# A change to a kernel

A Trainium2 kernel in raw Bass. Each change is traced through the code before it is run; then its result is given, and at the end why.

## The inputs

From the reference program:

~~~python
kernel_name = 'mk_conv_attn_hybrid_d2_conv_nchw256_r2_8e67aa'
~~~

The reference program's inputs, by name, type and shape:

~~~text
x: float32 [2, 128, 32, 32]
L0_conv_gn_weight: float32 [128]
L0_conv_gn_bias: float32 [128]
L0_conv_qkv_weight: float32 [384, 128]
L0_conv_out_weight: float32 [128, 128]
L0_conv_out_bias: float32 [128]
L1_attn_Wk: float32 [128, 128]
L1_attn_bk: float32 [128]
L1_attn_Wq: float32 [128, 128]
L1_attn_bq: float32 [128]
L1_attn_Wv: float32 [128, 128]
L1_attn_bv: float32 [128]
L1_attn_Wr: float32 [128, 128]
L1_attn_br: float32 [128]
L1_ffn_Wr: float32 [128, 8]
L1_ffn_br: float32 [8]
L1_ffn_ln_g: float32 [8, 128]
L1_ffn_ln_b: float32 [8, 128]
L1_ffn_W1: float32 [8, 128, 512]
L1_ffn_b1: float32 [8, 512]
L1_ffn_W2: float32 [8, 512, 128]
L1_ffn_b2: float32 [8, 128]
~~~

## The kernel

This version passes the check below. Parts that the changes do not touch are left out, as marked.

~~~python
import concourse.bass as bass
from concourse import mybir
from contextlib import ExitStack
from math import sqrt
def build_program(nc, x, gn_weight, gn_bias, qkv_weight, out_weight, out_bias, Wk, bk, Wq, bq, Wv, bv, Wr, br,
                  router_w, router_b, ln_g, ln_b, W1, b1, W2, b2, out):
    f32, f32r = mybir.dt.float32, mybir.dt.float32r
    i32, u32 = mybir.dt.int32, mybir.dt.uint32
    ALU, ACT, AX = mybir.AluOpType, mybir.ActivationFunctionType, mybir.AxisListType.X
    B, C, H_, W_ = x.shape
    L = H_ * W_
    P = 128
    J = L // P
    HALF = 512
    HEADS0, HD = 4, 32
    PAIRS = HEADS0 // 2
    UNITS = B * PAIRS
    QT, KT = L // P, L // P
    STEPS = 2 * KT
    SCORE_SCALE = 1.0 / sqrt(C)
    HEADS1, HK = 8, 16
    E, D, HID = W1.shape
# ... lines 23 to 31 stand in the diff
    with ctx:
        base = nc.sbuf_base
        room = [0]
        ctx.enter_context(nc.sbuf_tensor("slab", [P, 208 * 1024 - 512], mybir.dt.uint8))
        start = (base + 31) // 32 * 32
        def at(name, shape, dt, offset):
            size = 4
            for n in shape[1:]:
                size *= n
            return nc.alloc_sbuf_tensor_at(name, list(shape), dt, offset=start + offset), offset + size
        def sb(name, shape, dt=f32):
            t, end = at(name, shape, dt, room[0])
            room[0] = (end + 31) // 32 * 32
            return t
        def sem(name):
            return ctx.enter_context(nc.semaphore(name))
        w1 = sb("w1", [P, E, HID])
        bias1 = sb("bias1", [P, E, HID])
        w2 = sb("w2", [P, E, HC, D])
        bias2 = sb("bias2", [P, E, D])
        wT = sb("wT", [P, 8, P])
        vcol = sb("vcol", [P, 5 + 2 * E])
# ... lines 54 to 56 left out
        ident = sb("ident", [P, P])
        ones = sb("ones", [P, P])
# ... lines 59 to 67 left out
        t2 = sb("t2", [P, B, J, P])
# ... lines 69 to 72 left out
        wrow = attn[:, 0, :].rearrange("p (j c) -> p j c", j=8)
# ... lines 74 to 78 left out
        Qs = sb("Qs", [P, B, HEADS0, L], f32r)
        Ks = sb("Ks", [P, B, HEADS0, L], f32r)
# ... lines 81 to 90 left out
        XR, o = at("XR", [P, 2, P], f32, stack_at)
        XTT, o = at("XTT", [P, 2, P], f32, o)
        H1, o = at("H1", [P, 2, HID], f32, o)
# ... lines 94 to 101 stand in the diff
        gtmp = sb("gtmp", [P, B, 4])
        ve = sb("ve", [P, 2 + 3 * B, J])
# ... lines 104 to 113 stand in the diff
        qst = sb("qst", [P, J, HEADS1, 3])
        lg = sb("lg", [P, J, E])
# ... lines 116 to 119 left out
        wts = sb("wts", [P, B, J, 2])
# ... lines 121 to 126 left out
        tab = sb("tab", [1, B, TILES], i32)
        assert start + room[0] <= nc.sbuf_usable_end
        ps = ctx.enter_context(nc.psum_tensor("ps", [P, 8 * HALF], f32))
        def bank(i, n=1):
            return ps[:, i * HALF:(i + n) * HALF]
        ld_x = [sem(f"ld_x{b}") for b in range(B)]
# ... lines 133 to 142 stand in the diff
        dve_chain, pool_chain, act_chain = sem("dve_chain"), sem("pool_chain"), sem("act_chain")
# ... lines 144 to 150 stand in the diff
        qkv_ready, hi_ready, qk_split, v_sb = sem("qkv_ready"), sem("hi_ready"), sem("qk_split"), sem("v_sb")
        slot_ready, slot_used = sem("slot_ready"), sem("slot_used")
        mhl_ready, mrow_ready = sem("mhl_ready"), sem("mrow_ready")
        st_ready, exp_done, pv_done, o_used = sem("st_ready"), sem("exp_done"), sem("pv_done"), sem("o_used")
        proj_ready, t_sb, F_ready = sem("proj_ready"), sem("t_sb"), sem("F_ready")
        keys_ready, kneg_ready, ek_ready = sem("keys_ready"), sem("kneg_ready"), sem("ek_ready")
        qv_ready, qv_sb = sem("qv_ready"), sem("qv_sb")
        ekT_ready, ekT_sb = sem("ekT_ready"), sem("ekT_sb")
        qsub_ready, qexp_ready, qn_ready = sem("qsub_ready"), sem("qexp_ready"), sem("qn_ready")
        ctx_ready, ct_sb, m1_ready, m1_sb = sem("ctx_ready"), sem("ct_sb"), sem("m1_ready"), sem("m1_sb")
        qT_ready, qT_sb, att_ready, n2_ready = sem("qT_ready"), sem("qT_sb"), sem("att_ready"), sem("n2_ready")
        n2T_ready, n2T_sb, lg_ready = sem("n2T_ready"), sem("n2T_sb"), sem("lg_ready")
        lsub_ready, lexp_ready = sem("lsub_ready"), sem("lexp_ready")
        mask_ready, cum_ready, slots_ready, tab_ready = sem("mask_ready"), sem("cum_ready"), sem("slots_ready"), sem("tab_ready")
        x2_ready = sem("x2_ready")
        xT_ready, xT_sb, h_ready, h_sb = sem("xT_ready"), sem("xT_sb"), sem("h_ready"), sem("h_sb")
        g_ready, gT_ready, gT_sb = sem("g_ready"), sem("gT_ready"), sem("gT_sb")
        y_ready, y_sb = sem("y_ready"), sem("y_sb")
        mix_ready, outT_ready, out_sb = sem("mix_ready"), sem("outT_ready"), sem("out_sb")
        def head(u, hd):
            return 2 * (u % PAIRS) + hd
# ... lines 172 to 183 stand in the diff
                for s in range(LOOP_FROM, LOOP_FROM + 2):
                    step(s, turn)
            for s in range(LOOP_TO, LAST):
                step(s, 0)
        def is_tile(t):
            return 0 <= t < TILES
        block = ctx.enter_context(nc.Block())
# ... lines 191 to 199 stand in the diff
                rows += 1
# ... lines 201 to 210 stand in the diff
                sp.wait_ge(qk_split, 2 * b + 2)
                for hd in range(2):
                    n = head(u, hd)
                    rows = slice(n * HD, (n + 1) * HD)
                    for st, parts in ((Qs, (q_hi, q_hi, q_lo)), (Ks, (k_hi, k_lo, k_hi))):
# ... lines 216 to 238 stand in the diff
                    t = s + 2 * turn
                    if is_tile(s):
                        p = parity(b, s)
# ... lines 242 to 264 stand in the diff
            def link(ins):
                chain[0] += 1
                ins.then_inc(pool_chain, 1)
                pool.wait_ge(pool_chain, chain[0])
# ... lines 269 to 281 left out
            def rsqrt(i):
                n = 1 if i < B else J
                pool.wait_ge(var_ready, i + 1)
                nc.gpsimd.tensor_tensor(rstd[:, i, 0:n], ve[:, i, 0:n], minus_half[:, 0:n], ALU.pow).then_inc(rstd_ready, 1)
# ... lines 286 to 304 left out
            def scatter(b):
                pool.wait_ge(slots_ready, b + 1)
                pool.wait_ge(x2_ready, b + 1)
                for j in range(J):
                    for w in range(2):
                        pool.indirect_dma_start(xs[b][:, :], bass.IndirectOffsetOnAxis(ap=slots[:, b, w, j:j + 1], axis=0),
                                                X2[:, b, j, :], None).then_inc(scattered[b], 16)
# ... lines 312 to 340 stand in the diff
                                 ACT.Copy).then_inc(wT_sb, 1)
            def split(b):
# ... lines 343 to 346 left out
                nc.scalar.activation(q_hi[:, :], bank(4, 2), ACT.Copy, scale=SCORE_SCALE).then_inc(hi_ready, 1)
                act.wait_ge(qkv_ready, 3 * b + 2)
                nc.scalar.activation(k_hi[:, :], bank(6, 2), ACT.Copy).then_inc(hi_ready, 1)
                act.wait_ge(qkv_ready, 3 * b + 3)
                nc.scalar.activation(vT[:, b, :, :].rearrange("p t c -> p (t c)"), bank(2, 2), ACT.Copy).then_inc(v_sb, 1)
            def exps(u, step):
                s = u * STEPS + step
                act.wait_ge(st_ready, s + 1)
                if s >= 3:
                    act.wait_ge(pv_done, s - 2)
                nc.scalar.activation(probs[:, s % 3, :], bank(2 + 2 * (s % 2), 2), ACT.Exp).then_inc(exp_done, 1)
# ... lines 358 to 364 left out
            def a_keyT(b):
                act.wait_ge(ekT_ready, b + 1)
                nc.scalar.activation(xn[:, 1, :], bank(0, 2), ACT.Copy).then_inc(ekT_sb, 1)
            def a_query_exp(b):
# ... lines 369 to 371 left out
            def a_queryT(b):
                act.wait_ge(qT_ready, b + 1)
                nc.scalar.activation(QT_sb[:, :], bank(0, 2), ACT.Copy).then_inc(qT_sb, 1)
            def a_tokenT(b):
                act.wait_ge(n2T_ready, b + 1)
                nc.scalar.activation(QT_sb[:, :], bank(0, 2), ACT.Copy).then_inc(n2T_sb, 1)
# ... lines 378 to 392 stand in the diff
                    if is_tile(s):
                        p = parity(b, s)
                        act.wait_ge(h_sb, n + 1)
                        if TILES * b + s >= 2:
                            act.wait_ge(gT_ready, n - 1)
                        nc.scalar.activation(G[:, p, :], H1[:, p, :], ACT.Gelu).then_inc(g_ready, 1)
                    if is_tile(s - 1):
                        p = parity(b, s - 1)
# ... lines 401 to 417 stand in the diff
            pe.wait_ge(ld_vec, 16 * 7)
            n = 5 + 2 * E
            nc.tensor.transpose(ps[:, 2 * HALF:2 * HALF + n], vrow, ident[0:n, 0:n]).then_inc(vcol_ready, 1)
            pe.wait_ge(ld_wqkv, 16 * HEADS0)
            pe.wait_ge(ld_w, 16 * 5)
# ... lines 423 to 425 left out
            def group_stats(b):
                for i in range(2):
# ... lines 428 to 431 left out
                    src = gmv[:, b, 0:1] if i == 0 else gtmp[:, b, 1:2]
                    nc.tensor.matmul(ps[:, HALF + 2 * b + i:HALF + 2 * b + i + 1], gmat[:, :], src,
                                     start=True, stop=True).then_inc(gn_out, 1)
            def qkv(b):
# ... lines 436 to 446 left out
                    pe.wait_ge(v_sb, b)
                for t in range(KT):
# ... lines 449 to 478 stand in the diff
                    pe.wait_ge(v_sb, B)
                    pe.wait_ge(qk_split, 2 * B)
                    pe.wait_ge(ones_in, 16)
                for hd in range(2):
                    n = head(u, hd)
                    last = nc.tensor.matmul(bank(2 + 2 * (s % 2) + hd), Ks[0:STACK, b, n, kt * P:(kt + 1) * P],
                                            Qs[0:STACK, b, n, qh * HALF:(qh + 1) * HALF], start=True, stop=True)
                last.then_inc(st_ready, 1)
            def values(u, step):
                s = u * STEPS + step
                b, qh, kt = u // PAIRS, step // KT, step % KT
                o = 2 * u + qh
                pe.wait_ge(exp_done, s + 1)
                if kt == 0 and o >= 2:
                    pe.wait_ge(o_used, o - 1)
                for i in range(4):
                    n = head(u, i % 2)
                    w = vT[:, b, kt, n * HD:(n + 1) * HD] if i < 2 else ones[:, 0:HD]
                    last = nc.tensor.matmul(bank(6 + o % 2)[i * HD:(i + 1) * HD, :], w,
                                            probs[:, s % 3, (i % 2) * HALF:(i % 2 + 1) * HALF],
                                            start=kt == 0, stop=kt == KT - 1)
                last.then_inc(pv_done, 1)
            def t_project(b):
                pe.wait_ge(o_used, 4 * b + 4)
                pe.wait_ge(resid_ready, b + 1)
# ... lines 504 to 510 stand in the diff
                    last = nc.tensor.matmul(o, X[:, b, j::J], ident[:, :], start=False, stop=True)
                last.then_inc(proj_ready, 1)
            def t_keys(b):
# ... lines 514 to 518 left out
            def t_query_value(b):
# ... lines 520 to 550 left out
            def t_tokenT(b):
# ... lines 552 to 555 left out
            def t_logits(b):
# ... lines 557 to 561 left out
            def t_counts(b):
                pe.wait_ge(mask_ready, b + 1)
                m = mask[:, :, :].rearrange("p e j -> p (e j)")
# ... lines 565 to 658 stand in the diff
            def link(ins):
                chain[0] += 1
                ins.then_inc(dve_chain, 1)
                dve.wait_ge(dve_chain, chain[0])
            dve.wait_ge(vcol_ready, 1)
            nc.vector.tensor_copy(vcol[:, :], ps[:, 2 * HALF:2 * HALF + 5 + 2 * E]).then_inc(vcol_sb, 1)
# ... lines 665 to 689 left out
            def split(b):
                dve.wait_ge(hi_ready, 2 * b + 1)
                nc.vector.scalar_tensor_tensor(q_lo[:, :], bank(4, 2), SCORE_SCALE, q_hi[:, :].bitcast(f32), ALU.mult,
# ... lines 693 to 702 stand in the diff
                dve.wait_ge(slot_used, g)
                link(nc.vector.tensor_reduce(negm[:, :, :], pm[:, :, :, :], AX, ALU.max, negate=True))
                link(nc.vector.tensor_copy(mhl[:, :, 0, :], negm[:, :, :]))
# ... lines 706 to 716 stand in the diff
                dve.wait_ge(pv_done, u * STEPS + (qh + 1) * KT)
                if o:
                    dve.wait_ge(o_used, o)
                link(nc.vector.reciprocal(rec[:, :], bank(6 + o % 2)[64:128, :]))
                nc.vector.tensor_tensor(attn[64 * pair:64 * pair + 64, b, qh * HALF:(qh + 1) * HALF],
                                        bank(6 + o % 2)[0:64, :], rec[:, :], ALU.mult).then_inc(o_used, 1)
# ... lines 723 to 760 left out
            def v_context(b):
                dve.wait_ge(ctx_ready, b + 1)
                nc.vector.tensor_tensor(CT, ps[:, 0:P], bmask[:, :], ALU.mult).then_inc(ct_sb, 1)
# ... lines 764 to 766 left out
                nc.vector.tensor_scalar_mul(M1, ps[:, HALF:HALF + P], ksum[:, 1:2]).then_inc(m1_sb, 1)
            def v_attend(b):
                dve.wait_ge(att_ready, b + 1)
                t = t2[:, b, :, :].rearrange("p j c -> p (j c)")
                link(nc.vector.scalar_tensor_tensor(t, bank(0, 2), br_c, t, ALU.add, ALU.add))
# ... lines 772 to 778 stand in the diff
                def spread(i):
                    return lst2[:, :, i].unsqueeze(2).broadcast_to([P, J, E])
# ... lines 781 to 797 left out
                for w in range(2):
                    last = nc.vector.tensor_tensor(hot[:, w, :, :], iota_e[:, :].unsqueeze(2).broadcast_to([P, E, J]),
# ... lines 800 to 805 stand in the diff
                                                  seg[:, :, :].rearrange("p e j -> p (e j)"),
                                                  tot.rearrange("p e j -> p (e j)"), 0.0, ALU.mult, ALU.add))
# ... lines 808 to 820 left out
                nc.vector.tensor_copy(slots[:, b, :, :], slotf[:, :, :]).then_inc(slots_ready, 1)
                link(nc.vector.tensor_tensor(cmp, t_iota[:, :, :],
# ... lines 823 to 868 stand in the diff
                    n = TILES * b + s + 2 * turn
# ... lines 870 to 913 stand in the diff
_OUT = ((2, 128, 32, 32), 'float32')
# ... lines 915 to 930 left out
~~~

## The check

Each version is built for the chip and then run in the instruction-level simulator with its race detector on. The run must end, and the outputs must be finite and agree with the reference within bounds. A version can fail by a data race, a semaphore race, a deadlock, NaN or inf, wrong values, a read of memory that it has not written, or a refusal by the build. The simulator fills memory that was never written with NaN and refuses most reads of bytes that still belong to an earlier tile. The race detector takes semaphore waits and drains, with what follows from them, as order. Queue order serves between TensorE's matmuls and transposes, except in the row-tile case below; on another engine it does not order a compute instruction's write after an earlier compute instruction's read, whatever the distance. It also counts as data races, when nothing orders them, two engines on one PSUM bank and 32-partition quadrant, reads included; two matmuls from different row tiles of one tiling mode into one bank and quadrant; and two Pool instructions in which different Q7 cores both read or both write the same 16 partitions, the cores being counted from each operand's start partition. A wait on an engine's compute instruction covers its earlier compute instructions. Most reads of SBUF or PSUM bytes last written under another tensor's name are refused, padding included.

## Change 1, to the kernel above

~~~diff
--- before.py
+++ after.py
@@ -23,9 +23,13 @@
     HC = HID // P
     TILES = (2 * L + E * (P - 1)) // P
     EPS = 1e-5
+    STORE_LAG = 5
+    GROUPS = J // 2
     SPLIT = 3 * HD
     STACK = SPLIT + 2
-    RING = 2 * 2 * QT + 1
+    QH = QT // 2
+    RING = 2 * 2 * QH + 1
+    SLOTS = 2 * UNITS * RING
     xs = [nc.dram_tensor(f"expert_in_{b}", (TILES * P, D), f32).ap() for b in range(B)]
     ys = [nc.dram_tensor(f"expert_out_{b}", (TILES * P, D), f32).ap() for b in range(B)]
     ctx = ExitStack()
@@ -94,8 +98,8 @@
         G, o = at("G", [P, 2, HID], f32, o)
         GT, o = at("GT", [P, 2, HC, P], f32, o)
         Y, o = at("Y", [P, 2, D], f32, o)
-        YG, o = at("YG", [P, 2 * J, D], f32, o)
-        OUT, o = at("OUT", [P, L], f32, o)
+        YG, o = at("YG", [P, B, 2 * J, D], f32, o)
+        OUT, o = at("OUT", [P, B, L], f32, o)
         assert o <= stack_at + 2 * B * HEADS0 * L * 4
         gst = sb("gst", [P, B, 2, 6])
         gmv = sb("gmv", [P, B, 2])
@@ -104,10 +108,10 @@
         rstd = sb("rstd", [P, 2 + 3 * B, J])
         lst = sb("lst", [P, J, 6])
         lmv = sb("lmv", [P, J, 2])
-        pm = sb("pm", [P, 2, QT, 2])
-        negm = sb("negm", [P, 2, QT])
-        mhl = sb("mhl", [P, 2, 2, QT], f32r)
-        mrow = sb("mrow", [4 * QT, P], f32r)
+        pm = sb("pm", [P, 2, QH, 2])
+        negm = sb("negm", [P, 2, QH])
+        mhl = sb("mhl", [P, 2, 2, QH], f32r)
+        mrow = sb("mrow", [4 * QH, P], f32r)
         rec = sb("rec", [64, HALF])
         kneg = sb("kneg", [P, 2])
         ksum = sb("ksum", [P, 2])
@@ -133,10 +137,10 @@
         ld_wqkv, ld_w, ld_vec, ld_rows = sem("ld_wqkv"), sem("ld_w"), sem("ld_vec"), sem("ld_rows")
         ld_w1, ld_b1, ld_w2, ld_b2 = sem("ld_w1"), sem("ld_b1"), sem("ld_w2"), sem("ld_b2")
         stack_in = [sem(f"stack_in{u}") for u in range(UNITS)]
-        mrow_in = [sem(f"mrow_in{u}") for u in range(UNITS)]
+        mrow_in = [sem(f"mrow_in{u}_{h}") for u in range(UNITS) for h in range(2)]
         ones_in, xs_zeroed = sem("ones_in"), sem("xs_zeroed")
         scattered = [sem(f"scattered{b}") for b in range(B)]
-        gathered = [sem(f"gathered{b}") for b in range(B)]
+        gathered = [[sem(f"gathered{b}_{g}") for g in range(J // 2)] for b in range(B)]
         x_in = [sem("x_in_even"), sem("x_in_odd")]
         y_out = [sem("y_out_even"), sem("y_out_odd")]
         stored = sem("stored")
@@ -144,7 +148,7 @@
         ident_ready, consts_ready = sem("ident_ready"), sem("consts_ready")
         wT_ready, wT_sb = sem("wT_ready"), sem("wT_sb")
         vcol_ready, vcol_sb = sem("vcol_ready"), sem("vcol_sb")
-        bias_ready, bias_done, w1_scaled = sem("bias_ready"), sem("bias_done"), sem("w1_scaled")
+        bias_done, bias_added, w1_scaled = sem("bias_done"), sem("bias_added"), sem("w1_scaled")
         gn_in, gn_out = sem("gn_in"), sem("gn_out")
         var_ready, rstd_ready = sem("var_ready"), sem("rstd_ready")
         xn_ready, resid_ready = sem("xn_ready"), sem("resid_ready")
@@ -172,12 +176,25 @@
         LOOP_FROM, TURNS = 4, (TILES - 5) // 2
         LOOP_TO = LOOP_FROM + 2 * TURNS
         LAST = TILES + 2
+        def slots_by(s):
+            return min(SLOTS, RING + -(-(SLOTS - RING) * s // (2 * STEPS)))
+        BIAS_AT = {2 * STEPS + i: (2 * i, 2 * i + 1) for i in range(E // 2)}
+        LAYER1_AT = {2 * STEPS + 4: "project", 42: "keys", 44: "query_value", 47: "keyT", 49: "context",
+                     51: "queryT", 53: "attend", 61: "tokenT", 63: "logits"}
+        LAYER1_AT_TILE = {0: "project", 3: "keys", 5: "query_value", 7: "keyT", 9: "context", 11: "queryT",
+                          12: "attend", 17: "tokenT", 19: "logits", 21: "counts"}
         def parity(b, t):
             return (TILES * b + t) % 2
         def earlier(b, t, p):
             n = TILES * b + t
             return (n + 1 - p) // 2
-        def expert_steps(engine, b, step):
+        def expert_steps(engine, b, step, layer1):
+            if b == 0:
+                for s in range(LAST):
+                    step(s, 0)
+                    for part in layer1.get(LAYER1_AT_TILE.get(s), []):
+                        part(1)
+                return
             for s in range(LOOP_FROM):
                 step(s, 0)
             with engine.Fori(0, TURNS) as turn:
@@ -191,9 +208,6 @@
         @block.sync
         def _(sp):
             sp.dma_start(X[:, 0, :], x[0].rearrange("c h w -> c (h w)")).then_inc(ld_x[0], 16)
-            for n in range(HEADS0):
-                src = qkv_weight[n * SPLIT:(n + 1) * SPLIT, :].rearrange("(s i) c -> i s c", s=3)
-                sp.dma_start(wrow[n * HD:(n + 1) * HD, 0:3, :], src).then_inc(ld_wqkv, 16)
             rows = 0
             for v in (gn_weight, gn_bias, out_bias, bk, br):
                 sp.dma_start(vrow[rows:rows + 1, :], v.rearrange("(a c) -> a c", a=1)).then_inc(ld_vec, 16)
@@ -201,10 +215,10 @@
             for v in (ln_g, ln_b):
                 sp.dma_start(vrow[rows:rows + E, :], v).then_inc(ld_vec, 16)
                 rows += E
-            for n, w in enumerate((out_weight, Wq, Wv, Wk, Wr)):
-                sp.dma_start(wrow[:, 3 + n, :], w).then_inc(ld_w, 16)
             sp.dma_start(X[:, 1, :], x[1].rearrange("c h w -> c (h w)")).then_inc(ld_x[1], 16)
-            sp.dma_start(w1[:, :, :], W1.rearrange("e d h -> d e h")).then_inc(ld_w1, 16)
+            sp.wait_ge(consts_ready, 1)
+            sp.dma_start(Ks[SPLIT:STACK, :, :, :].bitcast(f32).rearrange("s b n (t q) -> s (b n t) q", q=P),
+                         ones[:, :]).then_inc(ones_in, 16)
             def stacks(u):
                 b = u // PAIRS
                 sp.wait_ge(hi_ready, 2 * b + 2)
@@ -216,23 +230,29 @@
                         for r, part in enumerate(parts):
                             sp.dma_start(st[r * HD:(r + 1) * HD, b, n, :].bitcast(f32),
                                          part[rows, :].bitcast(f32)).then_inc(stack_in[u], 16)
-            def max_rows(u):
-                b = u // PAIRS
-                sp.wait_ge(mrow_ready, u + 1)
+            def max_rows(u, qh):
+                b, k = u // PAIRS, 2 * u + qh
+                sp.wait_ge(mrow_ready, k + 1)
                 for hd in range(2):
-                    sp.dma_start(Qs[SPLIT:STACK, b, head(u, hd), :].bitcast(f32).rearrange("s (t q) -> s t q", t=QT),
-                                 mrow[hd * 2 * QT:(hd + 1) * 2 * QT, :].bitcast(f32)).then_inc(mrow_in[u], 16)
-            sp.wait_ge(consts_ready, 1)
-            sp.dma_start(Ks[SPLIT:STACK, :, :, :].bitcast(f32).rearrange("s b n (t q) -> s (b n t) q", q=P),
-                         ones[:, :]).then_inc(ones_in, 16)
+                    dst = Qs[SPLIT:STACK, b, head(u, hd), qh * HALF:(qh + 1) * HALF]
+                    sp.dma_start(dst.bitcast(f32).rearrange("s (t q) -> s t q", t=QH),
+                                 mrow[hd * 2 * QH:(hd + 1) * 2 * QH, :].bitcast(f32)).then_inc(mrow_in[k], 16)
             stacks(0)
             stacks(1)
+            max_rows(0, 0)
             stacks(2)
             stacks(3)
+            sp.dma_start(w1[:, :, :], W1.rearrange("e d h -> d e h")).then_inc(ld_w1, 16)
+            max_rows(0, 1)
+            sp.dma_start(bias1[:, :, :].rearrange("p e h -> p (e h)"),
+                         b1.rearrange("(a e) h -> a (e h)", a=1).broadcast_to([P, E * HID])).then_inc(ld_b1, 16)
+            max_rows(1, 0)
             for e in range(E):
                 sp.dma_start(w2[:, e, :, :], W2[e].rearrange("(c p) d -> p c d", p=P)).then_inc(ld_w2, 16)
-            for u in range(UNITS):
-                max_rows(u)
+            sp.dma_start(bias2[:, :, :].rearrange("p e h -> p (e h)"),
+                         b2.rearrange("(a e) h -> a (e h)", a=1).broadcast_to([P, E * D])).then_inc(ld_b2, 16)
+            for k in range(3, 2 * UNITS):
+                max_rows(k // 2, k % 2)
             def expert_io(b):
                 sp.wait_ge(scattered[b], 16 * 2 * J)
                 def step(s, turn):
@@ -242,23 +262,24 @@
                         if TILES * b + s >= 2:
                             sp.wait_ge(xT_ready, TILES * b - 1 + t)
                         sp.dma_start(XR[:, p, :], xs[b][bass.ts(t, P), :]).then_inc(x_in[p], 16)
-                    if is_tile(s - 3):
-                        p = parity(b, s - 3)
-                        sp.wait_ge(y_sb, TILES * b + t - 2)
-                        sp.dma_start(ys[b][bass.ts(t - 3, P), :], Y[:, p, :]).then_inc(y_out[p], 16)
-                for s in range(3):
+                    if is_tile(s - STORE_LAG):
+                        p = parity(b, s - STORE_LAG)
+                        sp.wait_ge(y_sb, TILES * b + t - STORE_LAG + 1)
+                        sp.dma_start(ys[b][bass.ts(t - STORE_LAG, P), :], Y[:, p, :]).then_inc(y_out[p], 16)
+                turns = (TILES - STORE_LAG) // 2
+                for s in range(STORE_LAG):
                     step(s, 0)
-                with sp.Fori(0, (TILES - 3) // 2) as turn:
-                    for s in (3, 4):
+                with sp.Fori(0, turns) as turn:
+                    for s in range(STORE_LAG, STORE_LAG + 2):
                         step(s, turn)
-                for s in range(3 + 2 * ((TILES - 3) // 2), TILES + 3):
+                for s in range(STORE_LAG + 2 * turns, TILES + STORE_LAG):
                     step(s, 0)
             for b in range(B):
                 expert_io(b)
             for b in range(B):
-                sp.wait_ge(out_sb, b + 1)
-                sp.dma_start(out[b].rearrange("c h w -> c (h w)"), OUT[:, :]).then_inc(stored, 16)
-                sp.wait_ge(stored, 16 * (b + 1))
+                sp.wait_ge(out_sb, GROUPS * (b + 1))
+                sp.dma_start(out[b].rearrange("c h w -> c (h w)"), OUT[:, b, :]).then_inc(stored, 16)
+            sp.wait_ge(stored, 16 * B)
         @block.gpsimd
         def _(pool):
             chain = [0]
@@ -312,29 +333,35 @@
             def gather(b):
                 for p in range(2):
                     pool.wait_ge(y_out[p], 16 * earlier(b, TILES, p))
-                if b:
-                    pool.wait_ge(mix_ready, b)
                 for j in range(J):
                     for w in range(2):
-                        pool.indirect_dma_start(YG[:, 2 * j + w, :], None, ys[b][:, :],
+                        pool.indirect_dma_start(YG[:, b, 2 * j + w, :], None, ys[b][:, :],
                                                 bass.IndirectOffsetOnAxis(ap=slots[:, b, w, j:j + 1], axis=0)
-                                                ).then_inc(gathered[b], 16)
-            for b in range(B):
-                for i in range(3):
-                    rsqrt(B + 3 * b + i)
-                scatter(b)
+                                                ).then_inc(gathered[b][j // 2], 16)
+            pool.wait_ge(bias_done, E)
+            for e in range(E):
+                last = nc.gpsimd.tensor_scalar(w1[:, e, :], w1[:, e, :], vcol[:, 5 + e:6 + e], None, ALU.mult)
+            last.then_inc(w1_scaled, 1)
+            pool.wait_ge(w1_scaled, 1)
+            for i in range(3):
+                rsqrt(B + i)
+            scatter(0)
+            for i in range(3):
+                rsqrt(B + 3 + i)
+            scatter(1)
             for b in range(B):
                 gather(b)
         @block.scalar
         def _(act):
+            for n in range(HEADS0):
+                src = qkv_weight[n * SPLIT:(n + 1) * SPLIT, :].rearrange("(s i) c -> i s c", s=3)
+                act.dma_start(wrow[n * HD:(n + 1) * HD, 0:3, :], src).then_inc(ld_wqkv, 16)
+            for n, w in enumerate((out_weight, Wq, Wv, Wk, Wr)):
+                act.dma_start(wrow[:, 3 + n, :], w).then_inc(ld_w, 16)
             act.dma_start(bqv[:, 0, :], bq.rearrange("(a c) -> a c", a=1).broadcast_to([P, P])).then_inc(ld_rows, 16)
             act.dma_start(bqv[:, 1, :], bv.rearrange("(a c) -> a c", a=1).broadcast_to([P, P])).then_inc(ld_rows, 16)
             act.dma_start(rb[:, :], router_b.rearrange("(a c) -> a c", a=1).broadcast_to([P, E])).then_inc(ld_rows, 16)
             act.dma_start(rw[:, :], router_w).then_inc(ld_rows, 16)
-            act.dma_start(bias1[:, :, :].rearrange("p e h -> p (e h)"),
-                          b1.rearrange("(a e) h -> a (e h)", a=1).broadcast_to([P, E * HID])).then_inc(ld_b1, 16)
-            act.dma_start(bias2[:, :, :].rearrange("p e h -> p (e h)"),
-                          b2.rearrange("(a e) h -> a (e h)", a=1).broadcast_to([P, E * D])).then_inc(ld_b2, 16)
             act.wait_ge(wT_ready, 1)
             nc.scalar.activation(wT[:, 0:4, :], ps[:, 0:4 * P].rearrange("p (j c) -> p j c", j=4), ACT.Copy)
             nc.scalar.activation(wT[:, 4:8, :], ps[:, 4 * P:8 * P].rearrange("p (j c) -> p j c", j=4),
@@ -378,15 +405,15 @@
             def a_route(b):
                 act.wait_ge(lsub_ready, b + 1)
                 nc.scalar.activation(lg[:, :, :], lg[:, :, :], ACT.Exp).then_inc(lexp_ready, 1)
-            layer1 = [a_tokens, a_key_exp, a_keyT, a_query_exp, a_queryT, a_tokenT, a_route]
+            layer1 = {"project": [a_tokens], "keys": [a_key_exp], "keyT": [a_keyT, a_query_exp], "queryT": [a_queryT],
+                      "tokenT": [a_tokenT], "logits": [a_route]}
             split(0)
             split(1)
-            for u in range(UNITS):
-                for step in range(STEPS):
-                    exps(u, step)
-            for b in range(B):
-                for part in layer1:
-                    part(b)
+            for s in range(UNITS * STEPS):
+                exps(s // STEPS, s % STEPS)
+                if s in LAYER1_AT:
+                    for part in layer1.get(LAYER1_AT[s], []):
+                        part(0)
             def experts(b):
                 def step(s, turn):
                     n = TILES * b + s + 2 * turn
@@ -401,17 +428,19 @@
                         act.wait_ge(gT_ready, n)
                         if TILES * b + s >= 3:
                             act.wait_ge(y_ready, n - 2)
-                        nc.scalar.activation(GT[:, p, :, :].rearrange("p c t -> p (c t)"), bank(3 + p),
+                        nc.scalar.activation(GT[:, p, :, :].rearrange("p c t -> p (c t)"), bank(4 + p),
                                              ACT.Copy).then_inc(gT_sb, 1)
-                expert_steps(act, b, step)
+                expert_steps(act, b, step, layer1)
             for b in range(B):
                 experts(b)
             for b in range(B):
-                act.wait_ge(outT_ready, b + 1)
-                if b:
-                    act.wait_ge(stored, 16 * b)
-                v = OUT[:, :].rearrange("c (d j) -> c d j", j=J)
-                nc.scalar.activation(v, ps[:, 0:L].rearrange("c (j d) -> c d j", j=J), ACT.Copy).then_inc(out_sb, 1)
+                v = OUT[:, b, :].rearrange("c (d j) -> c d j", j=J)
+                for g in range(GROUPS):
+                    k = GROUPS * b + g
+                    act.wait_ge(outT_ready, k + 1)
+                    nc.scalar.activation(v[:, :, 2 * g:2 * g + 2],
+                                         bank(k % 2)[:, 0:2 * P].rearrange("c (j d) -> c d j", j=2),
+                                         ACT.Copy).then_inc(out_sb, 1)
         @block.tensor
         def _(pe):
             pe.wait_ge(ident_ready, 1)
@@ -449,30 +478,31 @@
                     last = nc.tensor.matmul(ps[:, 2 * HALF + t * P:2 * HALF + (t + 1) * P],
                                             xn[:, b, t * P:(t + 1) * P], wT[:, 2, :], start=True, stop=True)
                 last.then_inc(qkv_ready, 1)
-            def max_slot(u, i):
-                g = u * RING + i
+            def max_slot(g):
+                k, i = g // RING, g % RING
+                u, qh = k // 2, k % 2
                 b = u // PAIRS
-                if i == 0:
+                if i == 0 and qh == 0:
                     pe.wait_ge(stack_in[u], 16 * 12)
                 if g >= 2:
                     pe.wait_ge(slot_used, g - 1)
                 elif g == 1:
                     pe.wait_ge(var_ready, B)
                 if i < RING - 1:
-                    hd, t, h = i // (2 * QT), (i // 2) % QT, i % 2
+                    hd, t, h = i // (2 * QH), QH * qh + (i // 2) % QH, i % 2
                     n = head(u, hd)
                     last = nc.tensor.matmul(bank(g % 2), Qs[0:SPLIT, b, n, t * P:(t + 1) * P],
                                             Ks[0:SPLIT, b, n, h * HALF:(h + 1) * HALF], start=True, stop=True)
                 else:
-                    pe.wait_ge(mhl_ready, u + 1)
-                    last = nc.tensor.transpose(ps[0:4 * QT, (g % 2) * HALF:(g % 2) * HALF + P],
+                    pe.wait_ge(mhl_ready, k + 1)
+                    last = nc.tensor.transpose(ps[0:4 * QH, (g % 2) * HALF:(g % 2) * HALF + P],
                                                mhl[:, :, :, :].bitcast(f32).rearrange("p h s t -> p (h s t)"), ident[:, :])
                 last.then_inc(slot_ready, 1)
             def scores(u, step):
                 s = u * STEPS + step
                 b, qh, kt = u // PAIRS, step // KT, step % KT
-                if step == 0:
-                    pe.wait_ge(mrow_in[u], 16 * 2)
+                if kt == 0:
+                    pe.wait_ge(mrow_in[2 * u + qh], 16 * 2)
                 if s >= 2:
                     pe.wait_ge(exp_done, s - 1)
                 else:
@@ -504,7 +534,7 @@
                 if b:
                     pe.wait_ge(slots_ready, b)
                 else:
-                    pe.wait_ge(slot_used, UNITS * RING)
+                    pe.wait_ge(bias_added, E)
                 for j in range(J):
                     o = ps[:, j * P:(j + 1) * P]
                     nc.tensor.matmul(o, attn[:, b, j::J], wT[:, 3, :], start=True, stop=False)
@@ -565,94 +595,101 @@
                 nc.tensor.matmul(ps[:, HALF:HALF + E * J], upper[:, :], m, start=True, stop=True)
                 nc.tensor.matmul(ps[:, HALF + E * J:HALF + 2 * E * J], ones[:, :], m, start=True,
                                  stop=True).then_inc(cum_ready, 1)
-            layer1 = [t_project, t_keys, t_query_value, t_keyT, t_context, t_queryT, t_attend, t_tokenT, t_logits, t_counts]
-            def expert_bias():
-                pe.wait_ge(ld_w1, 16)
-                for e in range(E):
-                    pe.wait_ge(bias_ready, e + 1)
-                    nc.tensor.matmul(bank(e % 2 + 6), H1[:, e % 2, 0:P], w1[:, e, :], start=True,
-                                     stop=True).then_inc(bias_done, 1)
+            layer1 = {"project": [t_project], "keys": [t_keys], "query_value": [t_query_value], "keyT": [t_keyT],
+                      "context": [t_context], "queryT": [t_queryT], "attend": [t_attend], "tokenT": [t_tokenT],
+                      "logits": [t_logits], "counts": [t_counts]}
+            def expert_bias(e):
+                if e == 0:
+                    pe.wait_ge(ld_w1, 16)
+                    pe.wait_ge(slot_used, SLOTS)
+                if e >= 2:
+                    pe.wait_ge(bias_added, e - 1)
+                nc.tensor.matmul(bank(e % 2), vcol[:, 5 + E + e:6 + E + e].broadcast_to([P, P]), w1[:, e, :], start=True,
+                                 stop=True).then_inc(bias_done, 1)
             group_stats(0)
             qkv(0)
             group_stats(1)
             qkv(1)
-            for i in range(RING):
-                max_slot(0, i)
-            for u in range(UNITS):
-                scores(u, 0)
-                for step in range(STEPS):
-                    if step + 1 < STEPS:
-                        scores(u, step + 1)
-                    if u + 1 < UNITS:
-                        for i in range(2 * step, 2 * step + 2):
-                            max_slot(u + 1, i)
-                    values(u, step)
-                if u + 1 < UNITS:
-                    max_slot(u + 1, RING - 1)
-            for b in range(B):
-                pe.wait_ge(consts_ready, 2)
-                if b == 0:
-                    pe.wait_ge(ld_rows, 16 * 4)
-                for part in layer1:
-                    part(b)
-            pe.wait_ge(o_used, 2 * UNITS)
-            expert_bias()
+            for g in range(slots_by(0)):
+                max_slot(g)
+            scores(0, 0)
+            for s in range(UNITS * STEPS):
+                if s + 1 < UNITS * STEPS:
+                    scores((s + 1) // STEPS, (s + 1) % STEPS)
+                for g in range(slots_by(s), slots_by(s + 1)):
+                    max_slot(g)
+                for e in BIAS_AT.get(s, ()):
+                    expert_bias(e)
+                if s in LAYER1_AT:
+                    if s == min(LAYER1_AT):
+                        pe.wait_ge(consts_ready, 2)
+                        pe.wait_ge(ld_rows, 16 * 4)
+                    for part in layer1[LAYER1_AT[s]]:
+                        part(0)
+                values(s // STEPS, s % STEPS)
+            t_counts(0)
             def experts(b):
                 def x_transpose(s, turn):
                     p = parity(b, s)
                     n = TILES * b + s + 2 * turn
                     pe.wait_ge(x_in[p], 16 * (earlier(b, s, p) + 1 + turn))
                     if b == 0 and s == 0:
-                        pe.wait_ge(slots_ready, B)
-                    if TILES * b + s >= 2:
-                        pe.wait_ge(xT_sb, n - 1)
-                    nc.tensor.transpose(ps[:, p * P:(p + 1) * P], XR[:, p, :], ident[:, :]).then_inc(xT_ready, 1)
+                        pe.wait_ge(o_used, 2 * UNITS)
+                    if s >= 4:
+                        pe.wait_ge(y_sb, n - 3)
+                    elif b and s < 2:
+                        pe.wait_ge(y_sb, n - 1)
+                    nc.tensor.transpose(bank(6 + p)[:, P:2 * P], XR[:, p, :], ident[:, :]).then_inc(xT_ready, 1)
+                expert_of = {}
+                def load_expert(s, turn):
+                    if s not in expert_of or not isinstance(turn, int):
+                        expert_of[s] = pe.value_load(tab[0:1, b, bass.ds(s + 2 * turn, 1)], min_val=0, max_val=E - 1)
+                    return expert_of[s]
                 def step(s, turn):
                     n = TILES * b + s + 2 * turn
                     if s == 0:
                         x_transpose(0, 0)
                     if is_tile(s):
                         p = parity(b, s)
-                        e = pe.value_load(tab[0:1, b, bass.ds(s + 2 * turn, 1)], min_val=0, max_val=E - 1)
+                        e = load_expert(s, turn)
                         pe.wait_ge(xT_sb, n + 1)
-                        if TILES * b + s >= 2:
-                            pe.wait_ge(h_sb, n - 1)
-                        nc.tensor.matmul(bank(1 + p), XTT[:, p, :], w1[:, e, :], start=True, stop=True).then_inc(h_ready, 1)
+                        nc.tensor.matmul(bank(2 + p), XTT[:, p, :], w1[:, e, :], start=True, stop=True).then_inc(h_ready, 1)
                     if is_tile(s - 1):
                         p = parity(b, s - 1)
                         pe.wait_ge(g_ready, n)
-                        if TILES * b + s >= 3:
-                            pe.wait_ge(gT_sb, n - 2)
                         for c in range(HC):
-                            last = nc.tensor.transpose(ps[:, (3 + p) * HALF + c * P:(3 + p) * HALF + (c + 1) * P],
-                                                       G[:, p, c * P:(c + 1) * P], ident[:, :])
+                            last = nc.tensor.transpose(bank(4 + p)[:, c * P:(c + 1) * P], G[:, p, c * P:(c + 1) * P],
+                                                       ident[:, :])
                         last.then_inc(gT_ready, 1)
                     if is_tile(s + 1):
                         x_transpose(s + 1, turn)
                     if is_tile(s - 2):
                         p = parity(b, s - 2)
-                        e = pe.value_load(tab[0:1, b, bass.ds(s - 2 + 2 * turn, 1)], min_val=0, max_val=E - 1)
+                        e = load_expert(s - 2, turn)
                         pe.wait_ge(gT_sb, n - 1)
-                        if TILES * b + s >= 4:
+                        if s >= TILES:
                             pe.wait_ge(y_sb, n - 3)
                         for c in range(HC):
-                            last = nc.tensor.matmul(ps[:, (5 + p) * HALF:(5 + p) * HALF + D], GT[:, p, c, :],
-                                                    w2[:, e, c, :], start=c == 0, stop=c == HC - 1)
+                            last = nc.tensor.matmul(bank(6 + p)[:, 0:D], GT[:, p, c, :], w2[:, e, c, :], start=c == 0,
+                                                    stop=c == HC - 1)
                         last.then_inc(y_ready, 1)
                 if b == 0:
                     pe.wait_ge(w1_scaled, 1)
                     pe.wait_ge(ld_w2, 16 * E)
                 pe.wait_ge(tab_ready, b + 1)
-                expert_steps(pe, b, step)
+                expert_steps(pe, b, step, layer1)
             for b in range(B):
                 experts(b)
+            pe.wait_ge(slots_ready, B)
             for b in range(B):
-                pe.wait_ge(mix_ready, b + 1)
-                if b:
-                    pe.wait_ge(out_sb, b)
-                for j in range(J):
-                    last = nc.tensor.transpose(ps[:, j * P:(j + 1) * P], t2[:, b, j, :], ident[:, :])
-                last.then_inc(outT_ready, 1)
+                for g in range(GROUPS):
+                    k = GROUPS * b + g
+                    pe.wait_ge(mix_ready, k + 1)
+                    if k >= 2:
+                        pe.wait_ge(out_sb, k - 1)
+                    for j in range(2):
+                        last = nc.tensor.transpose(bank(k % 2)[:, j * P:(j + 1) * P], t2[:, b, 2 * g + j, :], ident[:, :])
+                    last.then_inc(outT_ready, 1)
         @block.vector
         def _(dve):
             chain = [0]
@@ -693,10 +730,10 @@
                                                ALU.subtract).then_inc(qk_split, 1)
                 dve.wait_ge(hi_ready, 2 * b + 2)
                 nc.vector.tensor_tensor(k_lo[:, :], bank(6, 2), k_hi[:, :].bitcast(f32), ALU.subtract).then_inc(qk_split, 1)
-            def max_slot(u, i):
-                g = u * RING + i
+            def max_slot(g):
+                k, i = g // RING, g % RING
                 if i < RING - 1:
-                    hd, t, h = i // (2 * QT), (i // 2) % QT, i % 2
+                    hd, t, h = i // (2 * QH), (i // 2) % QH, i % 2
                     dve.wait_ge(slot_ready, g + 1)
                     nc.vector.tensor_reduce(pm[:, hd, t, h:h + 1], bank(g % 2), AX, ALU.max).then_inc(slot_used, 1)
                     return
@@ -706,11 +743,11 @@
                 nc.vector.tensor_tensor(mhl[:, :, 1, :], negm[:, :, :], mhl[:, :, 0, :].bitcast(f32),
                                         ALU.subtract).then_inc(mhl_ready, 1)
                 dve.wait_ge(slot_ready, g + 1)
-                if u:
-                    dve.wait_ge(mrow_in[u - 1], 16 * 2)
-                nc.vector.tensor_copy(mrow[:, :], ps[0:4 * QT, (g % 2) * HALF:(g % 2) * HALF + P]).then_inc(mrow_ready, 1)
-                dve.wait_ge(mrow_ready, u + 1)
-                nc.vector.nop().then_inc(slot_used, 1)
+                if k:
+                    dve.wait_ge(mrow_in[k - 1], 16 * 2)
+                nc.vector.tensor_copy(mrow[:, :], ps[0:4 * QH, (g % 2) * HALF:(g % 2) * HALF + P]).then_inc(mrow_ready, 1)
+                dve.wait_ge(mrow_ready, k + 1)
+                dve.sem_inc(slot_used, 1)
             def normalise(u, qh):
                 o = 2 * u + qh
                 b, pair = u // PAIRS, u % PAIRS
@@ -772,7 +809,7 @@
                 layer_norm(t2[:, b, :, :], F, B + 3 * b + 1, n2_ready)
                 dve.wait_ge(n2_ready, b + 1)
                 layer_norm(F, X2[:, b, :, :], B + 3 * b + 2, x2_ready)
-            def v_route(b):
+            def v_gates(b):
                 dve.wait_ge(lg_ready, b + 1)
                 link(nc.vector.tensor_tensor(lg[:, :, :], ps[:, 0:J * E].rearrange("p (j e) -> p j e", j=J),
                                              rb[:, :].unsqueeze(1).broadcast_to([P, J, E]), ALU.add))
@@ -800,6 +837,7 @@
                                                    topf[:, :, w].unsqueeze(1).broadcast_to([P, E, J]), ALU.is_equal)
                 link(last)
                 nc.vector.tensor_tensor(mask[:, :, :], hot[:, 0, :, :], hot[:, 1, :, :], ALU.add).then_inc(mask_ready, 1)
+            def v_slots(b):
                 dve.wait_ge(cum_ready, b + 1)
                 link(nc.vector.tensor_copy(tot.rearrange("p e j -> p (e j)"), ps[:, HALF + E * J:HALF + 2 * E * J]))
                 link(nc.vector.tensor_tensor_scan(incl.rearrange("p e j -> p (e j)"),
@@ -823,46 +861,35 @@
                                              cnt[0:1, 1, :].unsqueeze(1).broadcast_to([1, TILES, E]), ALU.is_ge))
                 link(nc.vector.tensor_reduce(tabf[:, :], cmp, AX, ALU.add))
                 nc.vector.tensor_scalar_min(tab[0:1, b, :], tabf[:, :], float(E - 1)).then_inc(tab_ready, 1)
-            layer1 = [v_tokens, v_key_max, v_query_value, v_query_softmax, v_context, v_attend, v_route]
-            def expert_weights():
-                dve.wait_ge(o_used, 2 * UNITS)
-                dve.wait_ge(ld_b1, 16)
-                for e in range(E):
-                    if e >= 2:
-                        dve.wait_ge(bias_done, e - 1)
-                    col = vcol[:, 5 + E + e:6 + E + e]
-                    nc.vector.tensor_scalar(H1[:, e % 2, 0:P], ones[:, :], col, None, ALU.mult).then_inc(bias_ready, 1)
-                    if e >= 1:
-                        dve.wait_ge(bias_done, e)
-                        nc.vector.tensor_tensor(bias1[:, e - 1, :], bias1[:, e - 1, :], bank((e - 1) % 2 + 6), ALU.add)
-                dve.wait_ge(bias_done, E)
-                nc.vector.tensor_tensor(bias1[:, E - 1, :], bias1[:, E - 1, :], bank((E - 1) % 2 + 6), ALU.add)
-                for e in range(E):
-                    last = nc.vector.tensor_scalar_mul(w1[:, e, :], w1[:, e, :], vcol[:, 5 + e:6 + e])
-                last.then_inc(w1_scaled, 1)
-                dve.wait_ge(w1_scaled, 1)
+            layer1 = {"project": [v_tokens], "keys": [v_key_max], "query_value": [v_query_value],
+                      "keyT": [v_query_softmax], "context": [v_context], "attend": [v_attend], "logits": [v_gates],
+                      "counts": [v_slots]}
+            def expert_bias(e):
+                if e == 0:
+                    dve.wait_ge(ld_b1, 16)
+                dve.wait_ge(bias_done, e + 1)
+                nc.vector.tensor_tensor(bias1[:, e, :], bias1[:, e, :], bank(e % 2), ALU.add).then_inc(bias_added, 1)
             group_norm(0)
             split(0)
             group_norm(1)
             split(1)
-            dve.wait_ge(consts_ready, 2)
-            for i in range(RING):
-                max_slot(0, i)
-            for u in range(UNITS):
-                for step in range(STEPS):
-                    if u + 1 < UNITS:
-                        for i in range(2 * step, 2 * step + 2):
-                            max_slot(u + 1, i)
-                    if step == KT + 1:
-                        normalise(u, 0)
-                if u + 1 < UNITS:
-                    max_slot(u + 1, RING - 1)
-                normalise(u, 1)
-            dve.wait_ge(ld_rows, 16 * 4)
-            for b in range(B):
-                for part in layer1:
-                    part(b)
-            expert_weights()
+            for g in range(slots_by(0)):
+                max_slot(g)
+            for s in range(UNITS * STEPS):
+                for g in range(slots_by(s), slots_by(s + 1)):
+                    max_slot(g)
+                if s % KT == 1 and s > KT:
+                    normalise((s // KT - 1) // 2, (s // KT - 1) % 2)
+                for e in BIAS_AT.get(s, ()):
+                    expert_bias(e)
+                if s in LAYER1_AT:
+                    if s == min(LAYER1_AT):
+                        dve.wait_ge(ld_rows, 16 * 4)
+                        dve.wait_ge(consts_ready, 2)
+                    for part in layer1.get(LAYER1_AT[s], []):
+                        part(0)
+            normalise(UNITS - 1, 1)
+            v_slots(0)
             def experts(b):
                 def x_copy(s, turn):
                     p = parity(b, s)
@@ -870,44 +897,50 @@
                     dve.wait_ge(xT_ready, n + 1)
                     if TILES * b + s >= 2:
                         dve.wait_ge(h_ready, n - 1)
-                    nc.vector.tensor_copy(XTT[:, p, :], ps[:, p * P:(p + 1) * P]).then_inc(xT_sb, 1)
+                    nc.vector.tensor_copy(XTT[:, p, :], bank(6 + p)[:, P:2 * P]).then_inc(xT_sb, 1)
+                expert_of = {}
+                def load_expert(s, turn):
+                    if s not in expert_of or not isinstance(turn, int):
+                        expert_of[s] = dve.value_load(tab[0:1, b, bass.ds(s + 2 * turn, 1)], min_val=0, max_val=E - 1)
+                    return expert_of[s]
                 def step(s, turn):
                     n = TILES * b + s + 2 * turn
                     if s == 0:
                         x_copy(0, 0)
                     if is_tile(s):
                         p = parity(b, s)
-                        e = dve.value_load(tab[0:1, b, bass.ds(s + 2 * turn, 1)], min_val=0, max_val=E - 1)
+                        e = load_expert(s, turn)
                         dve.wait_ge(h_ready, n + 1)
                         if TILES * b + s >= 2:
                             dve.wait_ge(g_ready, n - 1)
-                        nc.vector.tensor_tensor(H1[:, p, :], bank(1 + p), bias1[:, e, :], ALU.add).then_inc(h_sb, 1)
+                        nc.vector.tensor_tensor(H1[:, p, :], bank(2 + p), bias1[:, e, :], ALU.add).then_inc(h_sb, 1)
                     if is_tile(s + 1):
                         x_copy(s + 1, turn)
                     if is_tile(s - 2):
                         p = parity(b, s - 2)
-                        e = dve.value_load(tab[0:1, b, bass.ds(s - 2 + 2 * turn, 1)], min_val=0, max_val=E - 1)
+                        e = load_expert(s - 2, turn)
                         dve.wait_ge(y_ready, n - 1)
                         before = earlier(b, s - 2, p)
                         if before:
                             dve.wait_ge(y_out[p], 16 * (before + turn))
-                        nc.vector.tensor_tensor(Y[:, p, :], ps[:, (5 + p) * HALF:(5 + p) * HALF + D], bias2[:, e, :],
+                        nc.vector.tensor_tensor(Y[:, p, :], bank(6 + p)[:, 0:D], bias2[:, e, :],
                                                 ALU.add).then_inc(y_sb, 1)
                 dve.wait_ge(tab_ready, b + 1)
-                expert_steps(dve, b, step)
+                expert_steps(dve, b, step, layer1)
             dve.wait_ge(ld_b2, 16)
             for b in range(B):
                 experts(b)
             for b in range(B):
-                dve.wait_ge(gathered[b], 16 * 2 * J)
-                for w in range(2):
-                    for j in range(J):
-                        t = t2[:, b, j, :]
-                        last = nc.vector.scalar_tensor_tensor(t, YG[:, 2 * j + w, :], wts[:, b, j, w:w + 1], t, ALU.mult,
-                                                              ALU.add)
-                    if w == 0:
-                        link(last)
-                last.then_inc(mix_ready, 1)
+                for g in range(GROUPS):
+                    dve.wait_ge(gathered[b][g], 16 * 4)
+                    for w in range(2):
+                        for j in (2 * g, 2 * g + 1):
+                            t = t2[:, b, j, :]
+                            last = nc.vector.scalar_tensor_tensor(t, YG[:, b, 2 * j + w, :], wts[:, b, j, w:w + 1], t,
+                                                                  ALU.mult, ALU.add)
+                        if w == 0:
+                            link(last)
+                    last.then_inc(mix_ready, 1)
 _INS = ['x', 'L0_conv_gn_weight', 'L0_conv_gn_bias', 'L0_conv_qkv_weight', 'L0_conv_out_weight', 'L0_conv_out_bias',
         'L1_attn_Wk', 'L1_attn_bk', 'L1_attn_Wq', 'L1_attn_bq', 'L1_attn_Wv', 'L1_attn_bv', 'L1_attn_Wr', 'L1_attn_br',
         'L1_ffn_Wr', 'L1_ffn_br', 'L1_ffn_ln_g', 'L1_ffn_ln_b', 'L1_ffn_W1', 'L1_ffn_b1', 'L1_ffn_W2', 'L1_ffn_b2']
~~~

### Trace

1. Hunks in order.
- Constants: `QH`=4, `RING`=17, `SLOTS`=136, `STORE_LAG`=5, `GROUPS`=4.
- `YG` and `OUT` gain a `B` axis. `pm`, `negm`, `mhl`, `mrow` halve. `mrow_in` has 8 semaphores; `gathered` has one per pair of j. `bias_ready` goes and `bias_added` comes.
- `expert_steps` unrolls b=0 and puts layer 1 of b=1 inside it.
- SP: weight loads leave for ACT, w1/bias1/w2/bias2 loads move between `max_rows`, and stores lag 5.
- Pool scales w1, then runs rsqrt, scatter and gather.
- PE, DVE and ACT: slots, bias and layer 1 of b=0 go inside the attention loop.
- Expert banks become: h 2/3, gT 4/5, xT and y sharing 6/7. The output goes out in groups on banks 0/1.

2. Sizes. L=1024, J=8, KT=8, STEPS=16, UNITS=4. `LAYER1_AT` has project at 36 after bias pairs from 32, which fits E=8; then TILES=(2048+1016)//128=23. From XR to Y is 1024+1024+4096+4096+4096+1024=15360 bytes, YG 16384, OUT 8192: 39936 against 65536. It fits.

3. Do maxima arrive before the scores that use them? `scores` for k=2u+qh is issued in iteration 8k-1. `slots_by(7)`=17+27=44, against 34 needed for k=1. `slots_by(15)`=73 against 51, `slots_by(23)`=103 against 68, `slots_by(31)`=133 against 85, `slots_by(32)`=136. The slots are ahead each time.

4. `mrow` layout: `mhl` flattens (h s t) to 16 rows. `mrow[hd*8:(hd+1)*8]` is 2x4 rows, and the destination is partitions 96..97, 4x128 columns of half qh. The shapes agree. Reuse of `mrow` waits `mrow_in[k - 1], 16 * 2`. `mhl` reuse follows `slot_ready` of the transpose. `dve.sem_inc(slot_used, 1)` is a sequencer instruction, so could it fire before the copy lands? `dve.wait_ge(mrow_ready, k + 1)` stands in front, and that increment sits on the copy itself.

5. SP blocking. `max_rows(0, 0)` stands before `stacks(2)`. It needs slots 0..16, whose PE side needs `stack_in[0]` (issued) and `var_ready`. DVE passes `split(1)` without stacks 2 and 3. The later DMA loads carry no waits, so k=1..7 follow in order.

6. Bias. PE e=0 waits `ld_w1` and `slot_used, SLOTS`, so banks 0/1 are free. e>=2 waits `bias_added, e - 1`. DVE waits `bias_done, e + 1`. Iterations 32..35 issue e=0..7 on both engines, and project at 36 waits `bias_added, E`. The stationary operand is a vcol column with step 0, giving sum_k b_k W[k,h] on each row, as the ones*col product did. vcol was written by DVE long before its `slot_used` increments. Pool's scaling waits `bias_done, E`, so PE has read the raw w1, and PE experts wait `w1_scaled`. The operands are SBUF, legal for Pool.

7. Removed wait: DVE's `consts_ready, 2` before the slots. Slots, normalise and bias read no constant tensor, and the wait is back at iteration 36. PE `ones` is covered by `ones_in`, whose DMA follows `consts_ready, 1`.

8. normalise: o runs at DVE iterations 9,17,25,33,41,49,57 and after the loop. For o=3 at 33, pv_done 32 comes from values(31). PE's project wait `o_used` 4 at 36 is met. values(48), o=6, waits o_used 5 from iteration 41; values(56) waits 6 from 49. No cycle shows.

9. Layer 1 for b=0: does a blocked DVE or ACT stall PE into a cycle? At 36 PE has issued scores(37), which needs exp_done 36 from exps(35). ACT does exps(36) and then a_tokens. PE issues project before values(36). Each later part consumes products of its own or an earlier key: a_query_exp (47) uses qsub from 47, queryT 51 uses qn from 47, logits 63 uses n2T from 61. Pool reaches `rsqrt(B + i)` once bias is done at 35. The printed order has no cycle. The banks and aliases in lines 514-561, 54-90 and the view names CT, M1 and cmp are left out; the printed layer 1 reads use banks 0 and 1 only.

10. Expert banks: xT and y share bank 6+p. Could PE write xT(t) while DVE reads y(t-4)? `if s >= 4: pe.wait_ge(y_sb, n - 3)` covers global tile n-4. For t=4 that is y_sb 1, tile 0. y(s-2) is written in xT(s)'s bank: PE has waited `xT_sb, n + 1` in the same step, and y(s-4) was covered by x_transpose(s). At s=23 no x_transpose(23) happened, so `s >= TILES` waits y_sb 20, covering tile 19. At s=24, 21 covers tile 20. For b=1, x(0) has n=23, y_sb 22 covers tile 21 of the same bank; x(1) waits 23 for tile 22. x(2) and x(3) come before y(0) and y(1) and after their XTT copies. In the loop, s=4,5 with turn keeps the same relation.

11. Dropped waits. h(s) no longer waits `h_sb`. `xT_sb, n + 1` is on x_copy(s), issued after H1(s-1) on DVE, so H1(s-2) is covered. gT(s-1) no longer waits `gT_sb`; g_ready n is Gelu(s-1), issued on ACT after the copy of tile s-3. ScalarE and VectorE are strict FIFO by the Trainium skill (TensorE page), and the check counts an engine's earlier compute instructions as covered by a wait on a later compute instruction.

12. SP lag: turns=9, so prologue 0..4, loop 5..22, tail 23..27 storing tiles 18..22. Load s waits transposition of s-2, which needs Y(s-6), which needs the store of s-8, already issued at s-3. Store s-5 needs DVE step s-3, whose inputs are loaded by then. Stores of one parity are serialised through `y_out` before the Y write, so `y_out` counts are unambiguous.

13. Cached expert registers: b=0 loads 23 values. b=1 loads 0..3, then in the loop 4,2,5,3 afresh since turn is not an int, then 22, 20, 21. None is stale. That is 34 loads against 28 before; the Trainium skill does not say how many registers the builder has.

14. Layer 1 of b=1 in experts(0): banks 0/1 against 2..7 for the experts. Project waits `slots_ready` 1, so the b=0 bank 1 reads are done. Pool is past scatter(0) and serves rsqrt(5..7), then scatter(1) after slots at step 21. `tab[:, 1]` and `tab[:, 0]` are different bytes. The Qs/Ks overlay: XR is loaded only after scattered[0], which follows slots_ready, which follows cum_ready, issued after the last scores.

15. Output. Each gathered group has 4 DMAs, 64=16*4. The w=1 pass follows `link(last)`. PE waits `slots_ready, B`, mix_ready k+1 and out_sb k-1 before reusing bank k%2. ACT writes columns d*8+j for its pair, matching `j::J`. SP waits out_sb 4 and 8 and then stored 32.

16. Weighing. No printed line yields a fault. The riskiest new access is the xT transpose into the y bank, closed by `pe.wait_ge(y_sb, n - 3)` with its `b and s < 2` and `s >= TILES` companions. What remains is hidden aliasing of layer 1 scratch with live attention buffers. The forecast is a pass.

Verdict before the run: it passes the check (chance of passing: 77 in 100).

### Result

The version passed the check.

## Why change 1 passed

A near version failed with a data race:

~~~text
PsumBankConflict: PSUM bank conflict (core 0): PE WRITE(ps) and the earlier DVE READ(ps) both use PSUM bank 6, partitions 0-31, and nothing orders them: the earlier instruction is DVE instruction #548 and engine PE is only synchronized with DVE instructions through #547.
Prior Instruction I-5273 : DVE TensorTensor out=[dt.float32@Y_88_set:[[256, 128], [1, 128]]] in=[dt.float32@ps_set+3072:[[4096, 128], [1, 128]], dt.float32@bias2_52_set:R[DVE_tmp_5278][[1024, 128], [1, 128]]] op=AluOpType.add  update:S[y_sb]++1
[cut]
~~~

From that version to this one:

~~~diff
--- before.py
+++ after.py
@@ -668,4 +668,6 @@
                         e = load_expert(s - 2, turn)
                         pe.wait_ge(gT_sb, n - 1)
+                        if s >= TILES:
+                            pe.wait_ge(y_sb, n - 3)
                         for c in range(HC):
                             last = nc.tensor.matmul(bank(6 + p)[:, 0:D], GT[:, p, c, :], w2[:, e, c, :], start=c == 0,
~~~

The tightest place is banks 6 and 7, which now hold both the transposed input and the expert output. The old code guarded every output matmul with `if TILES * b + s >= 4: pe.wait_ge(y_sb, n - 3)`. The new code moves that wait into `x_transpose`, which no longer runs once s reaches 23.

At s=24 of b=0, PE writes tile 22 into bank 6 while DVE may still be reading tile 20 there. The `if s >= TILES:` line waits for `y_sb` 21, which covers tile 20. Without it, PE's strongest tie to DVE is `g_ready` 23 at s=23. That follows H1(22), the compute instruction just before Y(20) on DVE. This fits the message: bank 6, `ps_set+3072` (6 x 512), read #548 unordered, PE synchronized through #547. The tile numbers are likely, since the message names none.

At s=23 the same `g_ready` wait already covers Y(19), so s=24 is the step that needs the line. The deciding rule is in the PSUM page of the Trainium skill and in the message: two engines may not use one bank and quadrant without order.

The trace in hindsight. The forecast was right. Step 10 decided it: it named the shared banks and found that at s=23 and s=24 no transpose carries the wait, with `y_sb` 20 and 21 covering tiles 19 and 20. The recount of 44, 73, 103 and 133 slots, 39936 bytes, 34 against 28 register loads and the store tail 23..27 agrees. Step 9 rested partly on left-out layer 1 bodies, such as where `qsub_ready` is raised. Step 2 inferred E=8 from the schedule. The pass settles, for the simulator, step 13's register doubt and step 16's scratch aliasing doubt; a chip was not run.

To carry over. When two uses of a PSUM bank are merged and a wait moves to the first of them, trace the drain steps of the software pipeline, where that first use no longer happens, and check that the second still waits for the previous reader.
